# A change to a kernel

A Trainium2 kernel in raw Bass. Each change is traced through the code before it is run; then its result is given, and at the end why.

## The inputs

From the reference program:

~~~python
kernel_name = 'mk_recurrent_d1_jaxref_r4_a6d66e'
_drawn_inputs = setup_inputs
def setup_inputs(seed: int=0):
    np.random.seed(seed)
    _w = jnp.asarray
    def _L0_attn_setup():
        import jax, jax.numpy as jnp
        import numpy as np
        THETA = 10000.0
        def _rope_tables(seq_len, dk, dtype):
            pos = jnp.arange(seq_len, dtype=jnp.float32)[:, None]
            k = jnp.arange(dk // 2, dtype=jnp.float32)[None, :]
            angle = pos / THETA ** (2.0 * k / dk)
            return (jnp.sin(angle).astype(dtype), jnp.cos(angle).astype(dtype))
        def _apply_rope(t, sin, cos):
            even = t[..., 0::2]
            odd = t[..., 1::2]
            even_out = even * cos - odd * sin
            odd_out = even * sin + odd * cos
            out = jnp.stack([even_out, odd_out], axis=-1)
            return out.reshape(t.shape)
        key = jax.random.key(seed)
        ks = jax.random.split(key, 5)
        b, s, d = (2, 512, 256)
        std = np.sqrt(2.0 / (d + d))
        return {'x': jax.random.normal(ks[0], (b, s, d), dtype=jnp.float32), 'wq': jax.random.normal(ks[1], (d, d), dtype=jnp.float32) * std, 'wk': jax.random.normal(ks[2], (d, d), dtype=jnp.float32) * std, 'wv': jax.random.normal(ks[3], (d, d), dtype=jnp.float32) * std, 'wo': jax.random.normal(ks[4], (d, d), dtype=jnp.float32) * std}
    _L0_attn_in = _L0_attn_setup()
    def _L0_ffn_setup():
        import jax, jax.numpy as jnp
        import numpy as np
        DIM = 256
        HIDDEN = 768
        SCALE = 1.0 / 127.0
        def _dequant(w_int, dtype):
            return w_int.astype(dtype) * jnp.asarray(SCALE, dtype)
        key = jax.random.key(seed)
        k_x, k_g, k_u, k_d = jax.random.split(key, 4)
        x = jax.random.normal(k_x, (4, 512, DIM), dtype=jnp.float32)
        w_gate = jax.random.randint(k_g, (HIDDEN, DIM), -127, 128, dtype=jnp.int32)
        w_up = jax.random.randint(k_u, (HIDDEN, DIM), -127, 128, dtype=jnp.int32)
        w_down = jax.random.randint(k_d, (DIM, HIDDEN), -127, 128, dtype=jnp.int32)
        return {'x': x, 'w_gate': w_gate, 'w_up': w_up, 'w_down': w_down}
    _L0_ffn_in = _L0_ffn_setup()
    _d = {'L0_attn_x': _L0_attn_in['x'], 'L0_attn_wq': _L0_attn_in['wq'], 'L0_attn_wk': _L0_attn_in['wk'], 'L0_attn_wv': _L0_attn_in['wv'], 'L0_attn_wo': _L0_attn_in['wo'], 'L0_ffn_w_gate': _L0_ffn_in['w_gate'], 'L0_ffn_w_up': _L0_ffn_in['w_up'], 'L0_ffn_w_down': _L0_ffn_in['w_down']}
    _x0 = _d['L0_attn_x']
    _d['L0_attn_x'] = jax.random.normal(jax.random.fold_in(jax.random.key(seed), 1), (8, 1024, 256), dtype=_x0.dtype)
    del _x0
    return _d
def setup_inputs(seed=0):
    import zlib
    import numpy as np
    out = dict(_drawn_inputs(seed))
    spreads = {}
    factors = {}
    for name, (base, spread) in spreads.items():
        noise = np.random.default_rng([zlib.crc32(name.encode()), seed]).standard_normal(out[name].shape)
        drawn = base * np.exp(spread * noise) if base else spread * noise
        out[name] = jnp.asarray(drawn.astype(out[name].dtype))
    for name, factor in factors.items():
        out[name] = (out[name] * factor).astype(out[name].dtype)
    return out
~~~

## The kernel

This version passes the check below. Parts that the changes do not touch are left out, as marked.

~~~python
import concourse.bass as bass
from concourse import mybir
from contextlib import ExitStack
import struct
F32 = mybir.dt.float32
F16 = mybir.dt.float16
BF16 = mybir.dt.bfloat16
I32 = mybir.dt.int32
ACT = mybir.ActivationFunctionType
ALU = mybir.AluOpType
AX = mybir.AxisListType
P = 128
B, S, D = 8, 1024, 256
H, DK = 16, 16
# ... lines 15 to 20 left out
CH = 512
CT = CH // P
HALVES = S // CH
PAIRS = DK // 2
# ... lines 25 to 27 left out
VW = 32
PARTS = 2
STACK = 3 * DK
MAXROWS = 2
ROWS = STACK + MAXROWS
TILE = 64
# ... lines 34 to 43 left out
class Stage:
    def __init__(self, ctx, nc, name, k, per):
        self.sem = ctx.enter_context(nc.semaphore(name))
        self.k, self.per = k, per
        self.lead = per + 2
    def start(self, eng):
        eng.sem_inc(self.sem, self.lead * self.k)
    def after(self, step, count=None):
        loop, off = step
        count = self.k if count is None else count
        return loop * (self.per * self.k) + ((off + self.lead) * self.k + count)
def hold(eng, sem):
    eng.sem_inc(sem, 1)
def earlier(step, n):
    return step[0], step[1] - n
class Chain:
    def __init__(self, eng, sem):
        self.eng, self.sem, self.n = eng, sem, 0
    def __call__(self, instruction):
        instruction.then_inc(self.sem, 1)
        self.n += 1
        self.eng.wait_ge(self.sem, self.n)
def project_phase(nc, ps, keep, x, wq, wk, wv, wo, w_gate, w_up, w_down, cs, scratch):
    q_parts_d, k_parts_d, v_d, gate_d = scratch
    ident, identh, woT, gs, g_st = keep["ident"], keep["identh"], keep["woT"], keep["gs"], keep["g_st"]
    pick, future, exp_table, s_c = keep["pick"], keep["future"], keep["exp_table"], keep["s_c"]
    ctx = ExitStack()
    with ctx:
        sb = lambda n, s, d: ctx.enter_context(nc.sbuf_tensor(n, s, d))
        sem = lambda n: ctx.enter_context(nc.semaphore(n))
        stage = lambda n, k: Stage(ctx, nc, n, k, HALVES)
        wqkT = sb("wqkT", [P, 2, KD, 4, P], F16)
        wvT = sb("wvT", [P, 2, KD, D], F16)
        winv = sb("winv", [P, 4], F32)
        wguT = sb("wguT", [P, 2, MH, KD, P], F16)
        wdT = sb("wdT", [P, KD, MH, P], F16)
        trig = sb("trig", [P, 2, 2, S], F32)
        table = sb("table1", [1, 1], F32)
        negh = sb("negh", [P, CT], F32)
        xs = sb("xs", [P, 2, CT, D], F32)
        st = sb("st", [P, CT, 6], F32)
        mv = sb("mv", [P, CT, 2], F32)
        ve = sb("ve", [P, CT], F32)
        rstd = sb("rstd", [P, CT], F32)
        xn = sb("xn", [P, CT, D], F32)
        xh = sb("xh", [P, CT, D], F16)
        xl = sb("xl", [P, CT, D], F16)
        xTh = sb("xTh", [P, HALVES, CT, KD, P], F16)
        xTl = sb("xTl", [P, HALVES, CT, KD, P], F16)
        vs = sb("vs", [P, CT, H, VW], F32)
        s_trig = [sem(f"s_trig{c}") for c in range(HALVES)]
        s_ones = sem("s_ones")
        s_cast = sem("s_cast")
        s_max, s_maxT, s_scale = sem("s_max"), sem("s_maxT"), sem("s_scale")
        s_whi, s_wlo = sem("s_whi"), sem("s_wlo")
        s_held = sem("s_held")
        s_unfilled = sem("s_unfilled")
        s_wload = [sem(f"s_wload{i}") for i in range(4)]
        s_iload = [sem(f"s_iload{i}") for i in range(3)]
        s_ints = [sem(f"s_ints{i}") for i in range(3)]
        s_prep = sem("s_prep")
        s_wt = sem("s_wt")
        x_ld = [stage(f"x_ld{i}", 0) for i in range(2)]
        ln_stat, ln_aggr = stage("ln_stat", 1), stage("ln_aggr", 1)
        ln_ve, ln_rs, ln_xn = stage("ln_ve", 1), stage("ln_rs", 1), stage("ln_xn", 1)
        x_hi, x_lo = stage("x_hi", 1), stage("x_lo", 1)
        t_hi, t_lo = stage("t_hi", 16), stage("t_lo", 16)
        q_pe, k_pe, v_pe = stage("q_pe", 1), stage("k_pe", 1), stage("v_pe", 1)
        rot_mul, rot_add = stage("rot_mul", 2), stage("rot_add", 2)
        part_hi = stage("part_hi", 2)
        part_lo = stage("part_loq", 1), stage("part_lok", 1)
        v_act = stage("v_act", 1)
        gu_pe, silu, hid = stage("gu_pe", MH), stage("silu", MH), stage("hid", MH)
        LOW_POOL = 4
        hid_hi = stage("hid_hi", MH)
        lo_pool, lo_dve = stage("lo_pool", LOW_POOL), stage("lo_dve", MH - LOW_POOL)
# ... lines 120 to 123 left out
        x_v = x.rearrange("b (c a p) d -> b c p a d", c=HALVES, p=P)
        def x_arrived(eng, step):
            b, c = step
            if c >= HALVES:
                b, c = b + 1, c - HALVES
            eng.wait_ge(x_ld[c].sem, b * 16 + 16)
            return c
        def stats(dve, step):
            c = x_arrived(dve, step)
            dve.wait_ge(ln_aggr.sem, ln_aggr.after(earlier(step, 1)))
            for a in range(CT):
                ins = dve.bn_stats(st[:, a], xs[:, c, a])
            ins.then_inc(ln_stat.sem, 1)
            dve.wait_ge(ln_rs.sem, ln_rs.after(earlier(step, 1)))
            dve.wait_ge(ln_xn.sem, ln_xn.after(earlier(step, 1)))
            dve.wait_ge(ln_stat.sem, ln_stat.after(step))
            hold(dve, s_held)
            for a in range(CT):
                ins = dve.bn_aggr(mv[:, a], st[:, a])
            ins.then_inc(ln_aggr.sem, 1)
        def normalise(dve, step):
            c = step[1] % HALVES
# ... lines 146 to 152 left out
        def inverse_root(pool, step):
            pool.wait_ge(ln_xn.sem, ln_xn.after(earlier(step, 1)))
            pool.wait_ge(ln_aggr.sem, ln_aggr.after(step))
            hold(pool, s_held)
# ... lines 157 to 159 left out
        def high_tokens(act, step):
            act.wait_ge(t_hi.sem, t_hi.after(earlier(step, 1)))
            act.wait_ge(ln_xn.sem, ln_xn.after(step))
            act.activation(xh[:, :, :], xn[:, :, :], ACT.Copy).then_inc(x_hi.sem, 1)
# ... lines 164 to 167 left out
        def transpose_tokens(sp, step):
            c = step[1] % HALVES
            for src, dst, ready, done in ((xh, xTh, x_hi, t_hi), (xl, xTl, x_lo, t_lo)):
                sp.wait_ge(ready.sem, ready.after(step))
                hold(sp, s_held)
                sp.dma_start_transpose(dst[:, c].rearrange("p a k t -> p (a k) t"),
                                       src.rearrange("p a d -> p (a d)")[:, :]).then_inc(done.sem, 16)
        tq = [sb(f"rot{i}", [P, 2, 2, CH], F32) for i in range(2)]
        rr = [sb(f"rr{i}", [P, 2, CH], F32) for i in range(2)]
        parts = [[sb(f"parts{i}{j}", [P, PARTS, 2, CH], F16) for j in range(2)] for i in range(2)]
        NH = 4
        sg = sb("sg", [P, NH, CH], F32)
        h32 = sb("h32", [P, NH, CH], F32)
        hh = sb("hh", [P, MH, CH], F16)
        hl = sb("hl", [P, MH, CH], F16)
        raw = tq[1].rearrange("p t e s -> p (t e s)").rearrange("p (w d) -> p w d", d=D)
        rawi = sb("rawi", [P, 3 * MH, D], I32)
        rawh = sb("rawh", [P, 3 * MH, D], F16)
        wmax = sb("wmax", [P, 4], F32)
        wmaxT = sb("wmaxT", [4, 1], F32)
        ones4 = sb("ones4", [4, P], F32)
        diag4 = sb("diag4", [4, 4], F32)
        wbits = sb("wbits", [P, 4], I32)
        wscale = sb("wscale", [P, 4], F32)
        W_BANK = (4, 5, 0, 1)
        MAX_BANK = 7
        SCALED = 6
        def weight_pieces(i):
            if i < 2:
                view = lambda kd, eo: ps[:, W_BANK[i], kd * D:(kd + 1) * D].rearrange("p (h i two) -> p two i h", i=PAIRS, two=2)[:, eo]
                part = lambda hl, kd, eo: wqkT[:, hl, kd, 2 * i + eo, :].rearrange("p (i h) -> p i h", h=H)
                return [(part(0, kd, eo), part(1, kd, eo), view(kd, eo)) for kd in range(KD) for eo in range(2)]
            w = (wvT if i == 2 else woT)
            return [(w[:, 0].rearrange("p k e -> p (k e)"), w[:, 1].rearrange("p k e -> p (k e)"), ps[:, W_BANK[i], :])]
        qk_dst = [d.rearrange("b (r p) s -> b p r s", p=P) for d in (q_parts_d, k_parts_d)]
        gate_v = gate_d.rearrange("b (c a p) d -> b c p a d", c=HALVES, p=P)
        v_v = v_d.rearrange("b (c a) p e -> b c p a e", c=HALVES)
# ... lines 205 to 212 stand in the diff
                    chunk((B - 1, c), c + 1 < HALVES)
            @block.sync
            def _(sp):
                for s in (t_hi, t_lo, qk_st, v_st, g_st):
                    s.start(sp)
                sp.dma_start(xs[:, 0], x_v[0, 0]).then_inc(x_ld[0].sem, 16)
                for i, w in enumerate((wq, wk, wv, wo)):
                    sp.dma_start(raw[:, 2 * i:2 * i + 2, :], w.rearrange("(m p) d -> p m d", p=P)).then_inc(s_wload[i], 16)
                sp.dma_start(xs[:, 1], x_v[0, 1]).then_inc(x_ld[1].sem, 16)
                for i, w in enumerate((w_gate, w_up)):
                    sp.dma_start(rawi[:, MH * i:MH * (i + 1), :], w.rearrange("(m p) d -> p m d", p=P)).then_inc(s_iload[i], 16)
                def load_trig(c):
                    for t in range(2):
                        sp.dma_start(trig[:, t, :, c * CH:(c + 1) * CH], cs[:, t, :, c * CH:(c + 1) * CH]).then_inc(s_trig[c], 16)
                def transpose_ints(i):
                    sp.wait_ge(s_cast, i + 1)
                    dst = wguT[:, i].rearrange("p m k t -> p (m k) t") if i < 2 else wdT.rearrange("p k m t -> p (k m) t")
                    sp.dma_start_transpose(dst[:, :, :], rawh[:, MH * i:MH * (i + 1), :].rearrange("p m d -> p (m d)")).then_inc(s_ints[i], 16)
                transpose_tokens(sp, (0, 0))
                load_trig(0)
                sp.dma_start(rawi[:, 2 * MH:3 * MH, :].rearrange("p (a m) e -> p a (m e)", a=2),
                             w_down.rearrange("(a p) e -> p a e", p=P)).then_inc(s_iload[2], 16)
                transpose_ints(0)
                transpose_ints(1)
                load_trig(1)
# ... lines 238 to 249 stand in the diff
                        sp.wait_ge(gu_pe.sem, gu_pe.after(earlier(step, 1)))
                        transpose_tokens(sp, nxt(step))
                    for i in range(2):
                        sp.wait_ge(part_lo[i].sem, part_lo[i].after(step))
                        sp.dma_start(qk_dst[i][b, :, :, c * CH:(c + 1) * CH],
                                     parts[i][c].rearrange("p a e s -> p (a e) s")[:, :, :]).then_inc(qk_st.sem, 16)
                    sp.wait_ge(v_act.sem, v_act.after(step))
                    sp.dma_start(v_v[b, c], vs.rearrange("p a h v -> p a (h v)")[:, :, :]).then_inc(v_st.sem, 16)
                    sp.wait_ge(gate_act.sem, gate_act.after(step))
                    sp.dma_start(gate_v[b, c], gs[:, c]).then_inc(g_st.sem, 16)
                over_batches(sp, chunk)
                for s in (qk_st, v_st):
                    sp.wait_ge(s.sem, s.after((B - 1, HALVES - 1)))
            def slot_user(step, m):
                return (step, m - NH) if m >= NH else (earlier(step, 1), MH + m - NH)
            def wait_low(eng, step, m):
                if m < LOW_POOL:
                    eng.wait_ge(lo_pool.sem, lo_pool.after(step, m + 1))
                else:
                    eng.wait_ge(lo_dve.sem, lo_dve.after(step, m - LOW_POOL + 1))
            def low_part(eng, step, i):
                eng.wait_ge(rot_add.sem, rot_add.after(step, i + 1))
                eng.wait_ge(part_hi.sem, part_hi.after(step, i + 1))
                eng.tensor_tensor(parts[i][step[1]][:, 1], rr[i][:, :, :], parts[i][step[1]][:, 0],
                                  ALU.subtract).then_inc(part_lo[i].sem, 1)
            def low(eng, step, m):
                if m in (0, LOW_POOL):
                    eng.wait_ge(down_pe.sem, down_pe.after(earlier(step, 1)))
                eng.wait_ge(hid_hi.sem, hid_hi.after(step, m + 1))
                eng.tensor_tensor(hl[:, m], h32[:, m % NH], hh[:, m], ALU.subtract).then_inc((lo_pool if m < LOW_POOL else lo_dve).sem, 1)
            @block.vector
            def _(dve):
                for s in (ln_stat, ln_aggr, ln_xn, rot_mul, hid, part_lo[0], lo_dve):
                    s.start(dve)
                for s in (keep["max_dve"], keep["mx_join"]):
                    s.start(dve)
                for i in range(2):
                    ins = dve.memset(keep["mxp"][i][:, :, :, :], MASKED)
                ins.then_inc(s_unfilled, 1)
                dve.wait_ge(s_unfilled, 1)
                def weight_max(i):
                    dve.wait_ge(s_wload[i], 16)
                    dve.tensor_reduce(wmax[:, i:i + 1], raw[:, 2 * i:2 * i + 2, :].rearrange("p m d -> p (m d)"), axis=AX.X,
                                      op=ALU.max, apply_absolute_value=True).then_inc(s_max, 1)
                def weight_low(i):
                    dve.wait_ge(s_whi, i + 1)
                    for hi, lo, src in weight_pieces(i):
                        ins = dve.scalar_tensor_tensor(out=lo, in0=src, scalar=wscale[:, i:i + 1], in1=hi,
                                                       op0=ALU.mult, op1=ALU.subtract)
                    ins.then_inc(s_wlo, 1)
                stats(dve, (0, 0))
                for i in range(3):
                    weight_max(i)
                normalise(dve, (0, 0))
                weight_max(3)
                ch = Chain(dve, s_scale)
                dve.wait_ge(s_maxT, 1)
                ch(dve.tensor_reduce(wmaxT[:, :], ps[0:4, MAX_BANK, 0:P], axis=AX.X, op=ALU.max))
                dve.wait_ge(s_prep, 2)
                ch(dve.tensor_tensor(diag4[:, :], ident[0:4, 0:4], wmaxT[:, :].to_broadcast([4, 4]), ALU.mult))
                dve.wait_ge(s_maxT, 2)
                ch(dve.tensor_copy(wscale[:, :], ps[:, MAX_BANK, P:P + 4]))
                ch(dve.tensor_scalar(wbits[:, :], wscale[:, :].bitcast(I32), EXP_BITS, None, ALU.bitwise_and))
                ch(dve.tensor_scalar(wbits[:, :], wbits[:, :], float(LEAST << 23), None, ALU.max))
# ... lines 314 to 326 stand in the diff
                    dve.wait_ge(s_trig[c], 32)
                    dve.wait_ge(rot_add.sem, rot_add.after(earlier(step, 1), i + 1))
                    dve.wait_ge(pe_stage.sem, pe_stage.after(step))
                    for t in range(2):
                        ins = dve.tensor_tensor(tq[i][:, t], ps[:, (Q0, K0)[i]:(Q0, K0)[i] + 2, :],
                                                trig[:, t, :, c * CH:(c + 1) * CH], ALU.mult)
                    ins.then_inc(rot_mul.sem, 1)
                def hidden(step, m):
                    before, mb = slot_user(step, m)
                    dve.wait_ge(hid_hi.sem, hid_hi.after(before, mb + 1))
                    wait_low(dve, before, mb)
                    dve.wait_ge(silu.sem, silu.after(step, m + 1))
                    dve.scalar_tensor_tensor(out=h32[:, m % NH], in0=ps[:, FFN[m] + 1, :], scalar=QSCALE * HSCALE,
# ... lines 340 to 353 stand in the diff
                    for m in range(LOW_POOL, MH):
# ... lines 355 to 362 stand in the diff
                for s in (ln_ve, ln_rs, x_lo, rot_add, part_lo[1], lo_pool):
                    s.start(pool)
                prep = Chain(pool, s_prep)
                prep(pool.memset(ident[:, :], 0.0))
                prep(pool.affine_select(out=ident[:, :], in_=ident[:, :], compare_op=ALU.not_equal, fill=1.0,
                                        base=0, pattern=[[-1, P]], channel_multiplier=1))
                prep(pool.memset(ones4[:, :], 1.0))
                prep(pool.memset(table[:, :], 0.0))
                prep(pool.memset(negh[:, :], -0.5))
                for g in range(NG):
# ... lines 373 to 383 stand in the diff
                    ch(pool.memset(future[:, :, :, :], 0.0))
                    for turned, base in ((0, 0), (1, TILE), (1, -TILE)):
                        ch(pool.affine_select(out=pick[:, turned], in_=pick[:, turned], compare_op=ALU.not_equal, fill=1.0,
                                              base=base, pattern=[[-1, P]], channel_multiplier=1))
                    ch(pool.affine_select(out=future[:, 0], in_=future[:, 0], compare_op=ALU.is_ge, fill=MASKED,
                                          base=0, pattern=[[0, 4], [-1, P]], channel_multiplier=1))
                    for lo in (0, TILE):
                        f = future[:, 1, :, lo:lo + TILE]
                        ch(pool.affine_select(out=f, in_=f, compare_op=ALU.is_ge, fill=MASKED,
                                              base=lo - TILE, pattern=[[0, 4], [-1, TILE]], channel_multiplier=1))
                    ch(pool.memset(future[TILE:P, 1, :, TILE:P], MASKED))
                    ch(pool.memset(exp_table[:, :], 0.0))
                def rotated(step, i):
                    pool.wait_ge(part_hi.sem, part_hi.after(earlier(step, 1), i + 1))
                    pool.wait_ge(part_lo[i].sem, part_lo[i].after(earlier(step, 1)))
                    pool.wait_ge(rot_mul.sem, rot_mul.after(step, i + 1))
                    pool.tensor_tensor(rr[i][:, :, :], tq[i][:, :, 0, :], tq[i][:, :, 1, :], ALU.add).then_inc(rot_add.sem, 1)
# ... lines 401 to 413 stand in the diff
                for s in (x_hi, part_hi, v_act, silu, hid_hi, gate_act):
                    s.start(act)
                act.wait_ge(s_prep, 4)
                act.activation(table[:, :], table[:, :], ACT.Copy).then_inc(s_held, 1)
                def weight_high(i):
                    for hi, lo, src in weight_pieces(i):
                        ins = act.activation(hi, src, ACT.Copy, scale=wscale[:, i:i + 1])
                    ins.then_inc(s_whi, 1)
                def cast_ints(i):
                    act.wait_ge(s_iload[i], 16)
                    act.activation(rawh[:, MH * i:MH * (i + 1), :], rawi[:, MH * i:MH * (i + 1), :], ACT.Copy).then_inc(s_cast, 1)
                high_tokens(act, (0, 0))
                act.wait_ge(s_wt, 4)
# ... lines 427 to 437 stand in the diff
                    act.activation(parts[i][step[1]][:, 0], rr[i][:, :, :], ACT.Copy).then_inc(part_hi.sem, 1)
                def values(step):
                    act.wait_ge(s_prep, 7)
                    act.wait_ge(v_st.sem, v_st.after(earlier(step, 1)))
                    act.wait_ge(v_pe.sem, v_pe.after(step))
                    act.activation(vs[:, :, :, 0:DK].rearrange("p a h v -> p (a h) v"),
                                   ps[:, V0:V0 + 2, :].rearrange("p c (h v) -> p (c h) v", v=DK),
                                   ACT.Copy).then_inc(v_act.sem, 1)
                def gate(step, m):
                    before, mb = slot_user(step, m)
                    act.wait_ge(hid.sem, hid.after(before, mb + 1))
                    act.wait_ge(gu_pe.sem, gu_pe.after(step, m + 1))
                    act.activation(sg[:, m % NH], ps[:, FFN[m], :], ACT.Silu, scale=QSCALE).then_inc(silu.sem, 1)
                def high(step, m):
                    if m == 0:
                        act.wait_ge(down_pe.sem, down_pe.after(earlier(step, 1)))
                    act.wait_ge(hid.sem, hid.after(step, m + 1))
                    act.activation(hh[:, m], h32[:, m % NH], ACT.Copy).then_inc(hid_hi.sem, 1)
                def chunk(step, more):
                    if step[1] == 0:
# ... lines 458 to 463 stand in the diff
                    high_part(step, 1)
                    gate(step, 1)
                    high(step, 0)
                    gate(step, 2)
                    gate(step, 3)
                    high(step, 1)
                    high(step, 2)
                    for m in range(4, MH):
                        gate(step, m)
                        high(step, m - 1)
                    high(step, MH - 1)
                    act.wait_ge(g_st.sem, g_st.after(earlier(step, 2)))
                    for j in range(2):
                        act.wait_ge(down_pe.sem, down_pe.after(step, j + 1))
                        act.activation(gs[:, step[1], 2 * j:2 * j + 2].rearrange("p a d -> p (a d)"), ps[:, V0 + j, :],
                                       ACT.Silu, scale=QSCALE / HSCALE).then_inc(gate_act.sem, 1)
                over_batches(act, chunk)
            @block.tensor
            def _(pe):
                for s in (q_pe, k_pe, v_pe, gu_pe, down_pe, keep["max_pe"]):
                    s.start(pe)
                pe.wait_ge(s_prep, 3)
                for i in range(4):
                    pe.wait_ge(s_wload[i], 16)
                    for kd in range(KD):
                        for m in range(KD):
                            o = (kd * KD + m) * P
                            ins = pe.transpose(ps[:, W_BANK[i], o:o + P], raw[:, 2 * i + m, kd * P:(kd + 1) * P], ident[:, :])
                    ins.then_inc(s_wt, 1)
                pe.wait_ge(s_max, 4)
                pe.transpose(ps[0:4, MAX_BANK, 0:P], wmax[:, :], ident[:, :]).then_inc(s_maxT, 1)
# ... lines 495 to 501 stand in the diff
                        else:
                            pe.wait_ge(s_c, 9)
                        queries_by_keys(pe, ps, keep, s_held, (0, 0), u, T0)
                def chunk(step, more):
                    pe.wait_ge(t_hi.sem, t_hi.after(step))
                    pe.wait_ge(t_lo.sem, t_lo.after(step))
                    c = step[1]
                    products = ((xTh, 0), (xTl, 0), (xTh, 1))
                    terms = [(kd, xx, wp) for kd in range(KD) for xx, wp in products]
                    for i, done in enumerate((q_pe, k_pe)):
                        pe.wait_ge(s_wlo, i + 1)
                        pe.wait_ge(hid.sem, hid.after(earlier(step, 1), (MH, MH - 1)[i]))
                        for eo in range(2):
                            for n, (kd, xx, wp) in enumerate(terms):
                                ins = pe.matmul(ps[:, (Q0, K0)[i] + eo, :], wqkT[:, wp, kd, 2 * i + eo, :], xx[:, c, :, kd, :],
                                                start=n == 0, stop=n == len(terms) - 1)
                            if eo == 1:
                                ins.then_inc(done.sem, 1)
                            peek(step, f"{'qk'[i]}{eo}")
                    pe.wait_ge(gate_act.sem, gate_act.after(earlier(step, 1)))
                    pe.wait_ge(s_wlo, 3)
                    for a in range(CT):
                        for n, (kd, xx, wp) in enumerate(terms):
                            ins = pe.matmul(ps[:, V0 + a // 2, (a % 2) * D:(a % 2 + 1) * D], xx[:, c, a, kd, :],
                                            wvT[:, wp, kd, :], start=n == 0, stop=n == len(terms) - 1)
                    ins.then_inc(v_pe.sem, 1)
                    for m in range(MH):
                        if m < 2:
                            pe.wait_ge(rot_mul.sem, rot_mul.after(step, m + 1))
                        elif m == 2:
                            pe.wait_ge(v_act.sem, v_act.after(step))
                        else:
                            pe.wait_ge(hid.sem, hid.after(step, {3: 1, 4: 2, 5: 4}[m]))
                        for gu in range(2):
# ... lines 536 to 569 left out
                over_batches(pe, chunk)
PEEKS = ({"ffn1": 0, "ffn2": 1, "ffn3": 2, "ffn4": 3, "down0": 4, "down2": 5, "down4": 6},
         {"q0": 7, "q1": 8, "k0": 9, "ffn1": 10, "ffn2": 11, "ffn3": 12, "ffn4": 13, "down0": 14, "down2": 15, "down4": 16})
PEEKED = sum(len(p) for p in PEEKS)
# ... lines 574 to 602 left out
def load_stacks(sp, keep, parts_d, step):
# ... lines 604 to 606 left out
    for t in range(2):
        h, r = slice(g * GH + t * PAIR, g * GH + (t + 1) * PAIR), t * TILE
        sp.dma_start(qs[r:r + 2 * DK], q_v[b, 0:2 * DK, h]).then_inc(ld, 16)
        sp.dma_start(qs[r + 2 * DK:r + 3 * DK], q_v[b, 0:DK, h]).then_inc(ld, 16)
        sp.dma_start(ks[r:r + DK], k_v[b, 0:DK, h]).then_inc(ld, 16)
        sp.dma_start(ks[r + DK:r + 3 * DK], k_v[b, 0:2 * DK, h]).then_inc(ld, 16)
# ... lines 613 to 646 left out
def attention_phase(nc, ps, keep, x, scratch, out):
    q_parts_d, k_parts_d, v_d, gate_d = scratch
    ident, identh, woT, escale, oscale = (keep[n] for n in ("ident", "identh", "woT", "escale", "oscale"))
# ... lines 650 to 662 left out
    with ctx:
        sb = lambda n, s, d: ctx.enter_context(nc.sbuf_tensor(n, s, d))
# ... lines 665 to 677 left out
        gt = sb("gt", [P, HALVES, CT, D], F32)
        xt = sb("xt", [P, HALVES, CT, D], F32)
        zt = sb("zt", [P, HALVES, CT, D], F32)
# ... lines 681 to 683 left out
        s_held = sem("s_held2")
# ... lines 685 to 692 left out
        o_ld = [sem(f"o_ld{c}") for c in range(HALVES)]
        t_hi, t_lo, t_tr, t_ev, t_wo, t_out, t_mul, t_add = (Stage(ctx, nc, n, 1, QB) for n in (
            "ta_hi", "ta_lo", "t_tr", "t_ev", "t_wo", "t_out", "t_mul", "t_add"))
        o_st = [Stage(ctx, nc, f"o_st{c}", 16, 1) for c in range(HALVES)]
        O0, M0 = 2 * SLOTS, 2 * SLOTS + 1
        parts_d = q_parts_d, k_parts_d
        halves = lambda d: d.rearrange("b (c a p) d -> b c p a d", c=HALVES, p=P)
# ... lines 700 to 704 left out
        def ahead(step, n):
            b, g = step
            return not isinstance(b, int) or b * NG + g + n < B * NG
# ... lines 708 to 738 left out
        with nc.Block() as block:
            LAST = B - 1, NG - 1
            def over_groups(group, last_group):
                for b in range(B):
# ... lines 743 to 747 left out
            def output_tiles(step):
                b, g = step
                tiles = ((b - 2, QB - 1), (b - 1, 0)) if g == 0 else ((b - 1, 2 * g - 1), (b - 1, 2 * g))
                return [None if isinstance(t[0], int) and t[0] < 0 else t for t in tiles]
            last_tiles = [(B - 2, t) for t in range(2 * (NG - 1) - 1, QB)] + [(B - 1, t) for t in range(CT)]
            end_tiles = [(B - 1, t) for t in range(CT, QB)]
# ... lines 754 to 774 left out
            def _(sp):
# ... lines 776 to 794 left out
                def load_output(b, c):
                    if isinstance(b, int) and b == 0 and c == 0:
                        sp.wait_ge(g_st.sem, g_st.after((B - 1, HALVES - 1)))
# ... lines 798 to 824 left out
                store_output(B - 2, 1)
                load_output(B - 1, 1)
                store_output(B - 1, 0)
# ... lines 828 to 830 left out
                sp.wait_ge(o_st[0].sem, o_st[0].after((B - 1, 0)))
                sp.wait_ge(o_st[1].sem, o_st[1].after((B - 2, 0)))
                sp.wait_ge(s_stored, 16 * len(end_tiles))
            @block.gpsimd
            def _(pool):
                for s in (mx_parts, causal, t_hi, t_lo, t_mul, t_add):
                    s.start(pool)
                def split_max(step):
                    pool.wait_ge(mx_ld.sem, mx_ld.after(earlier(step, 1)))
                    pool.wait_ge(mx_neg.sem, mx_neg.after(step))
                    hold(pool, s_held)
# ... lines 842 to 844 left out
                def mask(step, n):
                    s, hs = EXPU[diag_units[n]]
                    pool.wait_ge(expo.sem, expo.after(step, diag_units[n] + 1))
                    hold(pool, s_held)
                    for at in diagonal(s):
                        blk = probs(step, s).rearrange("p (t j) s -> p t j s", t=2)[:, :, hs[0]:hs[-1] + 1, at:at + P]
                        pool.affine_select(out=blk, in_=blk, compare_op=ALU.is_ge, fill=0.0, base=0,
                                           pattern=[[0, 2], [0, len(hs)], [1, P]], channel_multiplier=-1).then_inc(causal.sem, 1)
# ... lines 853 to 912 left out
            def _(dve):
                for s in (mx_neg, o_rec, o_norm):
                    s.start(dve)
                def normalise(step, c):
# ... lines 917 to 922 left out
                    dve.reciprocal(rec[:, c], o[:, :, DK]).then_inc(o_rec.sem, 1)
                    dve.wait_ge(o_rec.sem, o_rec.after(step, c + 1))
                    dve.tensor_tensor(an[b % 2][:, c * CT:(c + 1) * CT, g * GH * DK:(g + 1) * GH * DK].rearrange("p q (h e) -> p q h e", e=DK),
                                      o[:, :, 0:DK].rearrange("p (q h) e -> p q h e", h=GH),
                                      rec[:, c].rearrange("p (q h) -> p q h", h=GH).unsqueeze(3).to_broadcast([P, CT, GH, DK]),
# ... lines 928 to 1003 left out
            def _(act):
# ... lines 1005 to 1007 left out
                act.activation(exp_table[:, :], exp_table[:, :], ACT.Exp).then_inc(s_held, 1)
# ... lines 1009 to 1022 left out
                def take_output(step, c):
                    act.wait_ge(o_pe.sem, o_pe.after(earlier(step, 1), c + 1))
                    act.wait_ge(pv_pe.sem, pv_pe.after(step, HALF_STEPS if c == 0 else NSTEP))
                    act.activation(ot[:, c], ps[:, O0, :], ACT.Copy).then_inc(o_act.sem, 1)
                def take_tile(tile, bank):
                    act.wait_ge(t_wo.sem, t_wo.after(earlier(tile, TILES)))
                    act.wait_ge(t_tr.sem, t_tr.after(tile))
                    act.activation(aT[:, tile[1] % TILES], ps[:, bank, 0:D].bitcast(F16).rearrange("p (l k t) -> p l k t", l=2, k=KD),
                                   ACT.Copy).then_inc(t_ev.sem, 1)
                def take_product(tile, bank):
                    act.wait_ge(t_mul.sem, t_mul.after(earlier(tile, TILES)))
                    act.wait_ge(t_wo.sem, t_wo.after(tile))
                    act.activation(ws[:, tile[1] % TILES], ps[:, bank, D:2 * D], ACT.Copy, scale=out_scale).then_inc(t_out.sem, 1)
# ... lines 1036 to 1061 left out
            def _(pe):
# ... lines 1063 to 1065 left out
                def keys_by_queries(step, u):
# ... lines 1067 to 1077 left out
                    hold(pe, s_held)
# ... lines 1079 to 1118 left out
                def transpose_tile(tile, bank):
                    pe.wait_ge(t_lo.sem, t_lo.after(tile))
                    for lo in range(2):
                        for kd in range(KD):
                            o = (lo * KD + kd) * P
                            ins = pe.transpose(ps[:, bank, 0:D].bitcast(F16)[:, o:o + P],
                                               ah[:, tile[1] % TILES, lo, kd * P:(kd + 1) * P], identh[:, :])
# ... lines 1126 to 1133 left out
                for n, (ms, u) in enumerate(first_maxima):
# ... lines 1135 to 1138 left out
                    queries_by_keys(pe, ps, keep, s_held, ms, u, slot_of(n - len(first_maxima)))
                    if (ms, u) == ((0, 0), NM - 1):
                        transpose_max((0, 0))
                def group(step, prev):
                    todo = maxima_of(step)
                    tiles = output_tiles(step)
                    for n in range(TURNS):
                        if ORDER[n] == "E":
                            keys_by_queries(step, E_TURN.index(n))
                        if ORDER[n] == "M" and M_TURN.index(n) < len(todo):
                            wait_slot(pe, step, n)
                            queries_by_keys(pe, ps, keep, s_held, *todo[M_TURN.index(n)], slot_of(n))
# ... lines 1151 to 1206 left out
def program(nc, x, wq, wk, wv, wo, w_gate, w_up, w_down, cs, out):
    nc.disable_value_cache = True
    q_parts_d = nc.dram_tensor("q_parts_d", [B, PARTS * 2 * P, S], F16).ap()
    k_parts_d = nc.dram_tensor("k_parts_d", [B, PARTS * 2 * P, S], F16).ap()
    v_d = nc.dram_tensor("v_d", [B, QB, P, H * VW], F32).ap()
    gate_d = nc.dram_tensor("gate_d", [B, S, D], F32).ap()
    with ExitStack() as ctx:
        ps = ctx.enter_context(nc.psum_tensor("ps", [P, 8, 512], F32))
        keep = {"ident": ctx.enter_context(nc.sbuf_tensor("ident", [P, P], F32)),
                "identh": ctx.enter_context(nc.sbuf_tensor("identh", [P, P], F16)),
                "woT": ctx.enter_context(nc.sbuf_tensor("woT", [P, 2, KD, D], F16)),
                "oscale": ctx.enter_context(nc.sbuf_tensor("oscale", [P, 1], F32)),
                "pick": ctx.enter_context(nc.sbuf_tensor("pick", [P, 2, P], BF16)),
                "future": ctx.enter_context(nc.sbuf_tensor("future", [P, 2, 4, P], BF16)),
                "exp_table": ctx.enter_context(nc.sbuf_tensor("exp_table", [1, 1], F32)),
                "s_c": ctx.enter_context(nc.semaphore("s_c")),
                "escale": ctx.enter_context(nc.sbuf_tensor("escale", [P, 1], F32)),
                "gs": ctx.enter_context(nc.sbuf_tensor("gs", [P, HALVES, CT, D], F32)),
                "qs": [ctx.enter_context(nc.sbuf_tensor(f"qs{g}", [P, PAIR, S], F16)) for g in range(NG)],
                "ks": [ctx.enter_context(nc.sbuf_tensor(f"ks{g}", [P, PAIR, S], F16)) for g in range(NG)],
                "mxp": [ctx.enter_context(nc.sbuf_tensor(f"mxp{i}", [P, GH, QB, SLOTS_Q], F32)) for i in range(2)],
# ... lines 1228 to 1230 left out
                "qk_ld": [ctx.enter_context(nc.semaphore(f"qk_ld{g}")) for g in range(NG)],
                "g_st": Stage(ctx, nc, "g_st", 16, HALVES)}
# ... lines 1233 to 1235 left out
def kernel(**inputs):
# ... lines 1237 to 1247 left out
    angle = _np.arange(S, dtype=f)[:, None] / f(10000.0) ** (f(2.0) * _np.arange(PAIRS, dtype=f)[None, :] / f(DK))
# ... lines 1249 to 1252 left out
    args.append(nc.dram_tensor("out_dram", (B, S, D), F32, kind="ExternalOutput").ap())
# ... lines 1254 to 1256 left out
~~~

## The check

Each version is built for the chip and then run in the instruction-level simulator with its race detector on. The run must end, and the outputs must be finite and agree with the reference within bounds. A version can fail by a data race, a semaphore race, a deadlock, NaN or inf, wrong values, a read of memory that it has not written, or a refusal by the build. The simulator fills memory that was never written with NaN and refuses most reads of bytes that still belong to an earlier tile. The race detector takes semaphore waits and drains, with what follows from them, as order. Queue order serves between TensorE's matmuls and transposes, except in the row-tile case below; on another engine it does not order a compute instruction's write after an earlier compute instruction's read, whatever the distance. It also counts as data races, when nothing orders them, two engines on one PSUM bank and 32-partition quadrant, reads included; two matmuls from different row tiles of one tiling mode into one bank and quadrant; and two Pool instructions in which different Q7 cores both read or both write the same 16 partitions, the cores being counted from each operand's start partition. A wait on an engine's compute instruction covers its earlier compute instructions. Most reads of SBUF or PSUM bytes last written under another tensor's name are refused, padding included.

## Change 1, to the kernel above

~~~diff
--- before.py
+++ after.py
@@ -205,8 +205,14 @@
         with nc.Block() as block:
             def nxt(step):
                 return step[0], step[1] + 1
+            def is_last(b):
+                return isinstance(b, int) and b == B - 1
+            def is_first(step):
+                return isinstance(step[0], int) and step == (0, 0)
             def over_batches(eng, chunk):
-                with eng.Fori(0, B - 1) as b:
+                for c in range(HALVES):
+                    chunk((0, c), True)
+                with eng.Fori(1, B - 1) as b:
                     for c in range(HALVES):
                         chunk((b, c), True)
                 for c in range(HALVES):
@@ -238,12 +244,12 @@
                 transpose_ints(2)
                 def chunk(step, more):
                     b, c = step
-                    if isinstance(b, int) and c == 0:
+                    if is_last(b) and c == 0:
                         sp.wait_ge(qk_st.sem, qk_st.after((0, HALVES - 1)))
                         sp.wait_ge(s_ones, NG)
                         for g in range(NG - 1):
                             load_stacks(sp, keep, (q_parts_d, k_parts_d), (0, g))
-                    if not isinstance(b, int):
+                    if not is_last(b):
                         sp.wait_ge(ln_xn.sem, ln_xn.after(step))
                         sp.dma_start(xs[:, c], x_v[b + 1, c]).then_inc(x_ld[c].sem, 16)
                     if more:
@@ -314,13 +320,14 @@
                 ch(dve.tensor_scalar(wscale[:, :].bitcast(I32), wbits[:, :], -1.0, float((254 + TARGET) << 23), ALU.mult, ALU.add))
                 assert ch.n == SCALED
                 ch(dve.tensor_scalar(winv[:, :].bitcast(I32), wbits[:, :], 1.0, float(-(TARGET << 23)), ALU.mult, ALU.add))
+                stats(dve, (0, 1))
                 weight_low(0)
                 weight_low(1)
                 ch(dve.scalar_tensor_tensor(out=keep["escale"][:, :], in0=winv[:, 0:1], scalar=1.0 / DK ** 0.5, in1=winv[:, 1:2],
                                             op0=ALU.mult, op1=ALU.mult))
                 ch(dve.tensor_tensor(keep["oscale"][:, :], winv[:, 2:3], winv[:, 3:4], ALU.mult))
                 def peek(step, place):
-                    if isinstance(step[0], int) and place in PEEKS[step[1]]:
+                    if is_last(step[0]) and place in PEEKS[step[1]]:
                         maximum(dve, ps, keep, (0, 0), PEEKS[step[1]][place], T0)
                 def rotate(step, i, pe_stage):
                     c = step[1]
@@ -340,14 +347,19 @@
                                              in1=sg[:, m % NH], op0=ALU.mult, op1=ALU.mult).then_inc(hid.sem, 1)
                 def chunk(step, more):
                     if more:
-                        stats(dve, nxt(step))
+                        if not is_first(step):
+                            stats(dve, nxt(step))
                         normalise(dve, nxt(step))
+                    if is_first(step):
+                        weight_low(2)
                     peek(step, "q0")
                     peek(step, "q1")
                     rotate(step, 0, q_pe)
                     peek(step, "k0")
                     rotate(step, 1, k_pe)
                     low_part(dve, step, 0)
+                    if is_first(step):
+                        weight_low(3)
                     for m in range(MH):
                         peek(step, f"ffn{m}")
                         hidden(step, m)
@@ -355,8 +367,6 @@
                         low(dve, step, m)
                     for n in range(CT + 1):
                         peek(step, f"down{n}")
-                weight_low(2)
-                weight_low(3)
                 over_batches(dve, chunk)
             @block.gpsimd
             def _(pool):
@@ -373,11 +383,6 @@
                     pool.memset(keep["ks"][g].rearrange("p j s -> p (j s)").bitcast(F32), MAX_UNITS).then_inc(s_ones, 1)
                 inverse_root(pool, (0, 0))
                 low_tokens(pool, (0, 0))
-                prep(pool.memset(vs[:, :, :, :], 0.0))
-                prep(pool.memset(vs[:, :, :, DK:DK + 1], 1.0))
-                prep(pool.memset(identh[:, :], 0.0))
-                prep(pool.affine_select(out=identh[:, :], in_=identh[:, :], compare_op=ALU.not_equal, fill=1.0,
-                                        base=0, pattern=[[-1, P]], channel_multiplier=1))
                 def constants():
                     ch = Chain(pool, s_c)
                     ch(pool.memset(pick[:, :, :], 0.0))
@@ -401,13 +406,20 @@
                 def chunk(step, more):
                     if more:
                         inverse_root(pool, nxt(step))
+                        if is_first(step):
+                            prep(pool.memset(vs[:, :, :, :], 0.0))
+                            prep(pool.memset(vs[:, :, :, DK:DK + 1], 1.0))
+                            prep(pool.memset(identh[:, :], 0.0))
+                            prep(pool.affine_select(out=identh[:, :], in_=identh[:, :], compare_op=ALU.not_equal, fill=1.0,
+                                                    base=0, pattern=[[-1, P]], channel_multiplier=1))
                         low_tokens(pool, nxt(step))
                     rotated(step, 0)
                     rotated(step, 1)
                     low_part(pool, step, 1)
                     for m in range(LOW_POOL):
                         low(pool, step, m)
-                constants()
+                    if is_first(step):
+                        constants()
                 over_batches(pool, chunk)
             @block.scalar
             def _(act):
@@ -427,11 +439,9 @@
                 act.wait_ge(s_scale, SCALED)
                 weight_high(0)
                 weight_high(1)
+                weight_high(2)
                 cast_ints(0)
-                weight_high(2)
                 cast_ints(1)
-                weight_high(3)
-                cast_ints(2)
                 def high_part(step, i):
                     act.wait_ge(qk_st.sem, qk_st.after(earlier(step, 2)))
                     act.wait_ge(rot_add.sem, rot_add.after(step, i + 1))
@@ -458,6 +468,9 @@
                         act.activation(table[:, :], table[:, :], ACT.Silu).then_inc(s_held, 1)
                     if more:
                         high_tokens(act, nxt(step))
+                    if is_first(step):
+                        weight_high(3)
+                        cast_ints(2)
                     high_part(step, 0)
                     values(step)
                     gate(step, 0)
@@ -495,7 +508,7 @@
                 pe.wait_ge(s_scale, 2)
                 pe.matmul(ps[:, MAX_BANK, P:P + 4], ones4[:, :], diag4[:, :], start=True, stop=True).then_inc(s_maxT, 1)
                 def peek(step, place):
-                    if isinstance(step[0], int) and place in PEEKS[step[1]]:
+                    if is_last(step[0]) and place in PEEKS[step[1]]:
                         u = PEEKS[step[1]][place]
                         if u:
                             pe.wait_ge(keep["max_dve"].sem, keep["max_dve"].after((0, 0), u))
~~~

### Trace

1. Hunks in order.
   - `over_batches`: batch 0 becomes plain Python, `Fori` runs 1..B-2, and `is_last` and `is_first` are new.
   - SP: `isinstance(b, int)` becomes `is_last(b)` around `load_stacks` and the `xs` reload.
   - DVE prologue: `stats(dve, (0, 1))` goes before `weight_low(0)`. `peek` is keyed on `is_last`.
   - DVE chunk: the first trip skips `stats`, runs `weight_low(2)` after `normalise`, and `weight_low(3)` after `low_part`.
   - Pool: the `vs` and `identh` preparation moves into the first chunk; `constants()` moves to that chunk's end.
   - ACT: `weight_high(2)` precedes `cast_ints(0)`; `weight_high(3)` and `cast_ints(2)` go after `high_tokens` of the first chunk.
   - PE: `peek` is keyed on `is_last`.

2. Loop arithmetic. Trips are b = 0 (ints), 1..6 (register), 7 (ints). `after` is linear: for `ln_xn`, k=1, per=2, lead=4, so (0,0) gives 5, (0,1) gives 6, (0,2) gives 7, and (1,0) gives 2+5 = 7. `earlier((0,0),2)` gives offset -2, value 3, below the start 4, so it passes. Every linear count continues across the peel.

3. Does batch 0 as ints trigger anything meant for batch 7? The printed tests now go through `is_last`, which is false for 0 and for a register. SP at (0,0) issues `x_v[1, 0]`, making `x_ld[0]` 32. DVE at chunk (0,1) runs `stats((0,2))`, which `x_arrived` maps to (1,0), waiting 32. In the middle, b=3 loads `x_v[4]`. At b=6 it loads `x_v[7]`, and b=7 loads none. `more` is false only at (7,1). PE lines 536 to 569 are left out and are not guessed at.

4. `stats(dve, (0, 1))` early. It waits `x_ld[1]` ≥ 16, which SP issues before any blocking wait on a cast. It waits `ln_aggr.after((0,0))` before overwriting `st`, and `ln_rs.after((0,0))` and `ln_xn.after((0,0))` before overwriting `mv`. `inverse_root(pool, (0, 0))` is in Pool's prologue and `normalise(dve, (0, 0))` is earlier on DVE, so both arrive. `ln_stat` is waited on before `bn_aggr`. No `ch` call is added, so `assert ch.n == SCALED` holds. The first chunk skips its own `stats`, so (0,1) is counted once.

5. Could SP block for ever in `transpose_ints(2)`, which needs `s_cast` ≥ 3 before SP's first chunk?
   - The third increment now comes in ACT's chunk (0,0), after `high_tokens(act, (0,1))`. That waits `t_hi` of (0,0), from SP's prologue `transpose_tokens(sp, (0, 0))`, and `ln_xn` of (0,1).
   - `normalise((0,1))` needs the reciprocal root of (0,1), which Pool makes at the head of its chunk from `ln_aggr` 6. Its own body is partly left out, but it was already run before SP's chunk could supply tokens for (0,1).
   - `cast_ints(2)` waits `s_iload[2]`, whose DMA SP issues before `transpose_ints(0)`. That one needs `s_cast` 1, from ACT's prologue. Nothing in this chain needs SP's chunk, so `s_cast` reaches 3.

6. `weight_low(2)` and PE's `pe.wait_ge(s_wlo, 3)`. DVE's order is `normalise`, `weight_low(2)`, `rotate` q. `s_whi` 3 comes from ACT's prologue. PE's q and k products need only `s_wlo` 1 and 2, from DVE's prologue. PE then gets 3 without any later PE work.

7. `weight_low(3)` sits behind `low_part(dve, step, 0)`, which waits `rot_add` 1 and `part_hi` 1. Pool supplies the first from `rot_mul`. ACT supplies the second in `high_part(step, 0)`, printed after `weight_high(3)` and `cast_ints(2)`. `weight_high(3)` has no wait of its own; `s_wt` 4 and `s_scale` were already passed. So `s_whi` 4 precedes `part_hi`, and DVE goes on to `hidden`.

8. Is a PSUM bank overwritten while delayed weights still sit in it? `W_BANK` puts wv in bank 0 and wo in bank 1. PE writes the Q0 pair after `s_wlo` 1, the K0 pair after 2 and the V0 pair after 3.
   - The constants Q0, K0, V0 and FFN are in left-out lines. The earlier version also let those three pairs be written before `s_wlo` 4, so a pair holding bank 1 would have raced there. That puts Q0, K0 and V0 outside bank 1; bank 0 is free at `s_wlo` 3 in any case.
   - FFN m=0, 1, 2 wait `rot_mul` 1, `rot_mul` 2 and `v_act`, the releases of those same pairs. m ≥ 3 waits `hid`, which DVE increments after `weight_low(3)`. The `T0` peeks come only in batch 7, long after a `hid` wait.
   - ACT reading bank 1 beside DVE reading bank 0 is two banks. DVE reads bank 1 only after `s_whi` 4. The Trainium skill makes bank plus 32-partition quadrant the unit of collision, and these differ.

9. Pool preparation. The prologue's `prep` count stops at 5 (ident twice, ones4, table, negh). `vs` makes 6 and 7, `identh` 8 and 9. ACT's `values` waits `s_prep` 7. Before those memsets Pool's chunk waits for `ln_xn` of (0,0) and the (0,1) statistics, all met in step 4. Is `vs` read or written earlier? ACT writes only after that wait, and SP stores only after `v_act`. The closure `prep` keeps its counter, and the block is emitted once since a register step is not first.

10. `constants()` at the end of Pool's first chunk. Each instruction is chained with a wait, including `future[TILE:P, 1, :, TILE:P]`, whose start at partition 64 makes different Q7 cores serve the same partitions. The Trainium skill says consecutive Pool instructions do not order cores; the `Chain` wait does. Its neighbour `low(pool, …)` writes `hl`, another buffer. Users reach it through `pe.wait_ge(s_c, 9)` in batch 7; the ninth step is the `future` memset, so the increments exist well before.

11. Moved ACT operations. `weight_high(2)` earlier only reads bank 0 after `s_wt` 4. `wvT` low parts follow `s_whi` 3. Cast order 0, 1, 2 is kept, so `s_cast` values still name the right `rawh` thirds. `raw`, which aliases `tq[1]`, is overwritten by `rotate` i=1 after `k_pe`; PE's raw transposes come earlier in its stream, and DVE's `weight_max` is covered by the `s_max` that PE waited on.

12. Weighing. No fault was found in the printed lines. The riskiest new access is DVE's late read of bank 1 in `weight_low(3)`, closed by the `hid` waits and by the pair releases of step 8. The riskiest wait is `s_cast` 3, closed by step 5. What remains uncertain is left-out code that may still test for an integer batch. The forecast is a pass.

Verdict before the run: it passes the check (chance of passing: 85 in 100).

### Result

The version failed with a data race.

~~~text
RaceCondition: Single-core race (core 0)
READ(table1) without proper synchronization with prior op WRITE(table1) which is Activation instruction #1, but this READ is only synchronized with Activation instructions through #0.
Prior Instruction I-1485 : ACT Activation wait:S[s_prep]>=4 out=[dt.float32@table1_set:[[1, 1], [1, 1]]] in=[dt.float32@table1_set:[[1, 1], [1, 1]], 0, 1, 0] func=ActivationFunctionType.Copy  update:S[s_held]++1
Current Instruction I-1504 : ACT Activation out=[dt.float32@table1_set:[[1, 1], [1, 1]]] in=[dt.float32@table1_set:[[1, 1], [1, 1]], 0, 1, 0] func=ActivationFunctionType.Silu  update:S[s_held]++1
~~~

## Trying a fix

The message names two ACT instructions on `table1`: the prologue `Copy` (Activation #1, after `s_prep` 4) and the `Silu` of chunk (0,0), whose known ACT progress stops at #0. ACT queue order alone does not make the `Copy` result visible to it. Before the change, `cast_ints(2)` waited `s_iload[2]` before the chunk. SP issues that DMA after `transpose_tokens(sp, (0, 0))` has waited `x_hi`, which ACT increments after the `Copy`, so that wait ordered both by accident. Moving `cast_ints(2)` into the first chunk, behind the `Silu`, removed it; the waits left in the prologue do not supply that order. A repair can give ACT a wait on its own progress past the `Copy`, or an explicit drain between the two. `x_hi` of the chunk's step is already issued, so waiting there keeps the moved cast in place. No other printed ACT dummy activation repeats over its own output.

~~~diff
--- before.py
+++ after.py
@@ -466,4 +466,5 @@
                 def chunk(step, more):
                     if step[1] == 0:
+                        act.wait_ge(x_hi.sem, x_hi.after(step))
                         act.activation(table[:, :], table[:, :], ACT.Silu).then_inc(s_held, 1)
                     if more:
~~~

For (0,0) the wait is `x_hi` 5: start 4 plus the increment of `high_tokens(act, (0, 0))`, which follows the `Copy`. A wait on that later ACT instruction covers the earlier one. For b from 1 to 7, `high_tokens` of (b,0) ran in the preceding chunk, so nothing blocks, and the previous `Silu` is covered too. Later increments come after the wait. The remaining risk is a second race, in the moved weight work or left-out lines, that this one hid. Chance of passing: 85 in 100.

The patched version passed the check.

The run confirms that an ACT wait on `x_hi` before the Silu closes the race, with the moved `cast_ints(2)` kept. It does not test later trips without that wait, nor a chip, where the patched version was not run. The patch cures the fault. It gives up issuing the Silu before `high_tokens` of the same step has completed. Placing the Silu behind `high_tokens(act, nxt(step))` would order it too, through `t_hi`.

## Why change 1 failed

The check takes waits and drains as order on ACT, not the queue, and a wait on a later ACT instruction covers the earlier ones. Before the change the Copy was protected only through SP's issue order ahead of the third integer load. The loads behind `cast_ints(0)` and `cast_ints(1)` are issued before `transpose_tokens(sp, (0, 0))`, so their waits prove nothing about ACT.

A chip would not be harmed: `table` holds 0.0 before and after the Copy, and no printed line uses its value as data. The patch therefore makes real the order that the check asks for, but by the printed lines it changes no result.

The trace in hindsight. Step 11 went wrong. It took up the moved ACT work and checked "Cast order 0, 1, 2 is kept, so `s_cast` values still name the right `rawh` thirds". It treated the move of `cast_ints(2)` as a matter of its own data, and did not list what `act.wait_ge(s_iload[i], 16)` proved to the instructions now ahead of it.

Step 5 had noted that SP issues this load "before `transpose_ints(0)`", but not that it comes after `transpose_tokens(sp, (0, 0))`. No step visited the first chunk's `act.activation(table[:, :], table[:, :], ACT.Silu)`, which the last ACT hunk prints as context a few lines above the moved calls. Listing ACT's waits between the Copy and the Silu (`ln_xn`, `s_wt`, `s_scale`, `s_iload[0]`, `s_iload[1]`, `t_hi` at its start value) shows that none follows an ACT completion.

Step 12 therefore ranked `weight_low(3)` and `s_cast` 3 as the risks, and the patched version passed with both left as the change made them. Its remark that what remained uncertain was left-out code was wrong too: the Copy, the Silu and the waits that decide the case are printed.

To carry over. When a call holding a wait moves later on a queue, list the earlier reads and writes that the wait ordered, the same engine's own included, and check each instruction it no longer precedes, dummy table-load activations included. An instruction that another wait still orders needs nothing more.
